# A change to a kernel

A Trainium2 kernel in raw Bass. Each change is traced through the code before it is run; then its result is given, and at the end why.

## The inputs

From the reference program:

~~~python
kernel_name = 'mk_conv_preact_d4_conv_nchw64_r2_d1e8b8'
~~~

The reference program's inputs, by name, type and shape:

~~~text
x: float32 [32, 32, 32, 32]
L0_conv_Wg: float32 [32, 8]
L0_conv_bg: float32 [8]
L0_conv_Wexp: float32 [8, 32, 32, 3, 3]
L0_conv_bexp: float32 [8, 32]
L1_conv_w_route: float32 [4, 32]
L1_conv_b_route: float32 [4]
L1_conv_w_experts: float32 [4, 32, 32, 3, 3]
L2_conv_codebook: float32 [512, 32]
L3_conv_w_grid: float32 [18, 32]
L3_conv_b_grid: float32 [18]
L3_conv_w_conv: float32 [32, 32, 3, 3]
~~~

## The kernel

This version passes the check below. Parts that the changes do not touch are left out, as marked.

~~~python
from contextlib import ExitStack
import numpy as np
import concourse.bass as bass
from concourse import mybir
ALU = mybir.AluOpType
ACT = mybir.ActivationFunctionType
AX = mybir.AxisListType
F32 = mybir.dt.float32
I32 = mybir.dt.int32
U32 = mybir.dt.uint32
BF16 = mybir.dt.bfloat16
F16 = mybir.dt.float16
B, C, H, W = 32, 32, 32, 32
PIX = H * W
IMG = 4
GROUPS = B // IMG
P = IMG * C
PS = 8
NV = H // PS + 1
PATCHES = NV * NV
WIN = PS + 2
G0 = NV * PS + 2
WROW = WIN * WIN
CUT = PS * WIN
E0 = 8
HALF = 4
ROWN = NV * PS * PS
E1 = 4
G1 = W + 2
TAPS = 9
CODES = 512
CCH = CODES // 128
TILES = PIX // 128
CORN = 4
TROWS = 9 * 128
XP3 = TROWS + G1 + 2
ROW = TAPS * CORN * C
TC = TAPS * C
EPS = 1e-5
AHEAD = 3
STORED_AHEAD = 16 * (IMG + 1)
WHOLE = float(3 << 22)
PARTS = 3
INPUTS = ["x", "Wg", "bg", "Wexp", "bexp", "w_route", "b_route", "w_mix", "codebook", "codebook_t",
          "w_grid", "b_grid", "w_conv", "ident", "pick_expert", "sum_experts", "same_image",
          "code_iota", "first_rank", "grid"]
def build(nc, A, out):
    ctx = ExitStack()
    with ctx:
        def sb(name, shape, dt=F32):
            return ctx.enter_context(nc.sbuf_tensor(name, shape, dt))
        def bank(name):
            return ctx.enter_context(nc.psum_tensor(name, [128, 512], F32))
        def sem(name):
            return ctx.enter_context(nc.semaphore(name))
# ... lines 56 to 119 left out
        NK = IMG * TILES * TAPS
# ... lines 121 to 132 left out
        PP = [P0, P1, P2, P3, P4]
        SCORES = [P0, P1, P3, P5]
        win_dram = nc.dram_tensor("windows", [IMG, C * PATCHES, WROW], F32).ap()
        sum_dram = nc.dram_tensor("window_means", [IMG, C * PATCHES], F32).ap()
        y_dram = nc.dram_tensor("y_patches", [IMG, C * PATCHES, PS * PS], F32).ap()
        table = [nc.dram_tensor(f"cells_{i}", [TROWS, CORN * C], F32).ap() for i in range(IMG)]
# ... lines 139 to 206 left out
        def schedule(eng, front, image_tiles):
            front(0, None)
            with eng.Fori(0, GROUPS - 1) as g:
                front(g + 1, g)
            for i in range(IMG):
                image_tiles(GROUPS - 1, i)
# ... lines 213 to 228 left out
            def store(b, i):
                if b is None:
                    return
                sp.wait_ge(fin_ready, IMG * b + i + 1)
                sp.wait_ge(stored, 16 * (IMG * b + i) + STORED_AHEAD)
                rows = A["out"].rearrange("(n p) m -> n p m", p=C)
                sp.dma_start(rows[bass.ds(IMG * b + i, 1)].rearrange("n p m -> (n p) m"),
                             fin[C * i:C * (i + 1), :]).then_inc(stored, 16)
# ... lines 237 to 273 left out
                def shift(i):
                    if i >= 2:
                        sp.wait_ge(cells_t, IMG * g + i - 1)
                    for q in range(CORN):
                        f = (q // 2) * G1 + q % 2
                        sp.dma_start(xs3[C * q:C * (q + 1), i % 2, :],
                                     xp3[C * i:C * (i + 1), f:f + TROWS]).then_inc(xs3_loaded[i % 2], 16)
                def write_table(i):
                    sp.wait_ge(cells_sb, 3 * (IMG * g + i + 1))
                    sp.sem_inc(sp_passed, 1)
                    if not isinstance(g, int):
                        sp.wait_ge(samp_ready, TILES * (IMG * (g - 1) + i + 1))
                        sp.sem_inc(sp_passed, 1)
                    sp.dma_start(table[i].rearrange("(n p) c -> p n c", p=128),
                                 cells.rearrange("p (n c) -> p n c", c=128)).then_inc(tabled[i], 16)
                sp.wait_ge(xn3_ready, g + 1)
                shift(0)
                shift(1)
                for i in range(IMG):
                    write_table(i)
                    if i + 2 < IMG:
                        shift(i + 2)
                    if i == 0:
                        store(b, 2)
                store(b, 3)
            schedule(sp, front, store)
            sp.wait_ge(stored, 16 * B + STORED_AHEAD)
        @block.gpsimd
        def _(pool):
            for i in range(IMG):
                r = slice(C * i, C * (i + 1))
                pool.dma_start(wmix[r], A["w_mix"]).then_inc(loaded_later, 16)
                pool.dma_start(wroute[r], A["w_route"]).then_inc(loaded_later, 16)
            pool.dma_start(broute[:], A["b_route"].partition_broadcast(128)).then_inc(loaded_later, 16)
            pool.dma_start(cb2[0:C, :], A["codebook_t"]).then_inc(loaded_later, 16)
            pool.dma_start(codes[:].rearrange("p (k c) -> p k c", c=C),
                          A["codebook"].rearrange("(k p) c -> p k c", p=128)).then_inc(loaded_later, 16)
            pool.dma_start(iota_f, A["code_iota"]).then_inc(loaded_later, 16)
            pool.dma_start(bgrid[:], A["b_grid"].partition_broadcast(128)).then_inc(loaded_later, 16)
            for r in range(3):
                n = min(128, TC - 128 * r)
                pool.dma_start(wc[0:n, r, :], A["w_conv"][128 * r:128 * r + n, :]).then_inc(loaded_later, 16)
            def seen(n):
                pool.wait_ge(gathered[n % 2], 16 * TAPS * (TILES * IMG // 2 * g + n // 2 + 1))
                pool.sem_inc(tile_ready, 1)
            with pool.Fori(0, GROUPS) as g:
                for i in range(IMG):
                    pool.wait_ge(tabled[i], 16 * (g + 1))
                    for t in range(TILES):
                        n = TILES * i + t
                        pool.wait_ge(granted, IMG * TILES * g + n + 1)
                        pool.sem_inc(pool_passed, 1)
                        for k in range(TAPS):
                            pool.indirect_dma_start(
                                ring[:, t, CORN * C * k:CORN * C * (k + 1)], None, table[i],
                                bass.IndirectOffsetOnAxis(ap=idx[:, i, t, k:k + 1], axis=0),
                            ).then_inc(gathered[t % 2], 16)
                        if n > 0:
                            seen(n - 1)
                seen(IMG * TILES - 1)
        @block.scalar
        def _(act):
            act.sem_inc(relu_done, AHEAD)
            act.sem_inc(turned_sb, AHEAD)
            act.sem_inc(yc_done, AHEAD)
            act.sem_inc(result_sb, AHEAD)
            def load_x(g):
                act.wait_ge(x3_ready, g)
                act.dma_start(xres[:], A["x"].rearrange("(g p) n -> g p n", p=P)[bass.ds(g, 1)]
                             .rearrange("g p n -> (g p) n")).then_inc(x_loaded, 16)
            def root(g, n):
                act.wait_ge(var_ready, 4 * g + n + 1)
                act.activation(sd[:], ve[:], ACT.Sqrt).then_inc(sd_ready, 1)
            def front(g, b):
                load_x(g)
                clear(b, 0)
                tiles(b, 0, 0, 1)
                root(g, 0)
                act.wait_ge(diff_ready, g + 1)
                act.activation(lg[:, 2], lg[:, 1], ACT.Exp).then_inc(exp_ready, 1)
                tiles(b, 0, 1, 6)
                def relu(v, i):
                    n = IMG * (NV * g + v) + i
                    for h in range(2):
                        act.wait_ge(conv0_done, 2 * n + h + 1)
                        act.activation(ex0[:, i, h, :], PP[2 * (i % 2) + h][:, 0:ROWN], ACT.Relu,
                                       bias=bexp[:, h:h + 1]).then_inc(relu_done, 1)
                def sums(v):
                    act.wait_ge(sum0_done, NV * g + v + 1 + AHEAD)
                    act.copy(yc[:, bass.ds(v * ROWN, ROWN)], P4[:, 0:ROWN]).then_inc(yc_done, 1)
                def row(v, i, t):
                    relu(v, 0)
                    relu(v, 1)
                    copy_samples(b, i, t)
                    relu(v, 2)
                    copy_samples(b, i, t + 1)
                    copy_result(b, i, t)
                    relu(v, 3)
                    copy_result(b, i, t + 1)
                row(0, 0, 6)
                for i in range(IMG):
                    act.wait_ge(win_out[i], 16 * (g + 1))
                clear(b, 1)
                with act.Fori(1, NV) as v:
                    sums(v - 1)
                    row(v, 1, 2 * v - 2)
                sums(NV - 1)
                clear(b, 2)
                tiles(b, 2, 0, 3)
                root(g, 1)
                act.wait_ge(z_ready, g + 1)
                act.activation(sm1[:, 2, :], sm1[:, 1, :], ACT.Exp, scale=-1.0).then_inc(ez_ready, 1)
                tiles(b, 2, 3, 5)
                root(g, 2)
                act.wait_ge(xn2_ready, g + 1)
                def stage(t, i):
                    n = IMG * (TILES * g + t) + i
                    act.wait_ge(score_done, n - 3 + AHEAD)
                    act.copy(xs2[0:C, i, :], xn2[C * i:C * (i + 1), bass.ds(128 * t, 128)]
                             ).then_inc(staged2, 1)
                def turn(t, i):
                    n = IMG * (TILES * g + t) + i
                    act.wait_ge(turned, n + 1 + AHEAD)
                    act.wait_ge(q_done, n - 1 + AHEAD)
                    act.copy(onehot_t[:, i % 2, :], P2[:, :]).then_inc(turned_sb, 1)
                def codes_out(t):
                    act.wait_ge(q_done, IMG * (TILES * g + t + 1) + AHEAD)
                    act.copy(qx[:, bass.ds(t, 1), :].rearrange("p a c -> p (a c)"), P4[:, 0:128]).then_inc(qx_ready, 1)
                def body(t, first, last):
                    for i in range(IMG):
                        if not last:
                            stage(t + 1, i)
                        turn(t, i)
                        if i == 0 and first:
                            tiles(b, 2, 5, 6)
                        if i == 1 and not first:
                            codes_out(t - 1)
                for i in range(IMG):
                    stage(0, i)
                body(0, True, False)
                with act.Fori(1, TILES - 1) as t:
                    body(t, False, False)
                body(TILES - 1, False, True)
                codes_out(TILES - 1)
                tiles(b, 2, 6, 8)
                root(g, 3)
                act.wait_ge(xn3_ready, g + 1)
                act.copy(xn2[:].rearrange("p (h w) -> p h w", w=W),
                         xp3[:, 0:G1 * G1].rearrange("p (h w) -> p h w", w=G1)[:, 1:H + 1, 1:W + 1]
                         ).then_inc(flat3_ready, 1)
                clear(b, 3)
                tiles(b, 3, 0, 1)
                def cells_copy(i):
                    for b in range(3):
                        act.wait_ge(cells_t, IMG * g + i + 1)
                        if b == 0:
                            if i > 0:
                                act.wait_ge(tabled[i - 1], 16 * (g + 1))
                            else:
                                act.wait_ge(tabled[IMG - 1], 16 * g)
                        m = 512 if b < 2 else 128
                        act.copy(cells[:, 512 * b:512 * b + m], PP[2 + b][:, 0:m]).then_inc(cells_sb, 1)
                cells_copy(0)
                cells_copy(1)
                tiles(b, 3, 1, 3)
                cells_copy(2)
                tiles(b, 3, 3, 6)
                cells_copy(3)
                tiles(b, 3, 6, 8)
            def clear(b, i):
                if b is not None:
                    act.wait_ge(stored, 16 * (IMG * (b - 1) + i + 1) + STORED_AHEAD)
                    act.sem_inc(act_passed, 1)
            def copy_samples(b, i, t):
                if b is None:
                    return
                n = TILES * (IMG * b + i) + t
                act.wait_ge(samp_turned, n + 1 + AHEAD)
                act.wait_ge(conv3_done, n + AHEAD)
                act.copy(samp_t[:, 0:2, :], PT[:, 0:256].rearrange("p (r n) -> p r n", r=2)).then_inc(samp_sb, 1)
                act.copy(samp_t[0:C, 2, :], PT[0:C, 256:384]).then_inc(samp_sb, 1)
            def copy_result(b, i, t):
                if b is None:
                    return
                r = slice(C * i, C * (i + 1))
                act.wait_ge(conv3_done, TILES * (IMG * b + i) + t + 1 + AHEAD)
                act.copy(fin[r, bass.ds(128 * t, 128)], PO[r, 0:128]).then_inc(result_sb, 1)
            def tiles(b, i, first, end):
                for t in range(first, end):
                    copy_samples(b, i, t)
                    if t > first:
                        copy_result(b, i, t - 1)
                copy_result(b, i, end - 1)
            def image_tiles(b, i):
                clear(b, i)
                copy_samples(b, i, 0)
                with act.Fori(1, TILES) as t:
                    copy_samples(b, i, t)
                    copy_result(b, i, t - 1)
                copy_result(b, i, TILES - 1)
            schedule(act, front, image_tiles)
        @block.vector
        def _(dve):
# ... lines 477 to 500 left out
            def prepare():
                for t in (xp1[:], xp3[:], bd1[:], xs2[:], cb2[C:2 * C, :], cb2[2 * C:, :]):
                    dve.memset(t, 0.0)
                dve.drain()
                dve.memset(xs2[C:C + 1, :, :], 1.0)
                dve.memset(negone[:], -1.0)
                dve.wait_ge(loaded_later, LOADS_LATER)
                dve.tensor_copy(iota[:], iota_f)
                dve.tensor_copy(ident_b[:], ident[:])
                g = grid[:].rearrange("p a (t k) -> p a t k", k=TAPS)
                bias = bgrid[:].rearrange("p (k a) -> p a k", a=2).unsqueeze(2)
                dve.tensor_tensor(g, g, bias.broadcast_to([128, 2, TILES, TAPS]), ALU.add)
                for k in range(PARTS):
                    dve.tensor_copy(codes_b[:, k, :], codes[:] if k == 0 else codes_rest)
                    dve.drain()
                    if k < PARTS - 1:
                        dve.tensor_tensor(codes_rest, codes[:] if k == 0 else codes_rest, codes_b[:, k, :],
                                          ALU.subtract)
                        dve.drain()
                dve.tensor_tensor(cbsq, cb2[0:C, :], cb2[0:C, :], ALU.mult).then_inc(sq_ready, 1)
                dve.wait_ge(norms_ready, 1)
                dve.tensor_copy(cb2[C:C + 1, :], P5[C:C + 1, :])
                dve.tensor_scalar(cb2[0:C, :], cb2[0:C, :], 2.0, None, ALU.mult)
            def front(g, b):
                tiles(b, 0, 0, 1)
                dve.wait_ge(x_loaded, 16 * (g + 1))
                grid0 = xp0[:].rearrange("p (h w) -> p h w", w=G0)
                norm(g, 0, xres[:], grid0[:, 1:H + 1, 1:W + 1])
                dve.drain()
                a = xp0[:]
                dve.tensor_reduce(rowsum[:], bass.AP(a.tensor, a.offset, [a.ap[0], [G0, G0], [PS, NV], [1, WIN]]),
                                  AX.X, ALU.add)
                dve.drain()
                a = rowsum[:]
                dve.tensor_reduce(wsum[:].rearrange("p (v h) -> p v h", h=NV),
                                  bass.AP(a.tensor, a.offset, [a.ap[0], [PS * NV, NV], [1, NV], [NV, WIN]]),
                                  AX.X, ALU.add)
                dve.drain()
                dve.tensor_scalar(wsum[:], wsum[:], 1.0 / (WIN * WIN), None, ALU.mult).then_inc(wsum_ready, 1)
                for v in range(NV):
                    a = grid0[:, PS * v:PS * v + WIN, :]
                    m = dve.tensor_copy(win[:, NV * v:NV * (v + 1), :].rearrange("p n (r q) -> p n r q", q=WIN),
                                        bass.AP(a.tensor, a.offset, [a.ap[0], [PS, NV], [G0, WIN], [1, WIN]]))
                m.then_inc(win_ready, 1)
                if b is None:
                    dve.wait_ge(loaded, LOADS)
                dve.wait_ge(feat_turned, g + 1)
                dve.tensor_copy(feat_t[:], P0[:, 128:128 + PATCHES]).then_inc(feat_sb, 1)
                dve.wait_ge(logit_ready, g + 1)
                dve.tensor_tensor(lg[:, 0], P0[0:PATCHES, 0:IMG * E0].rearrange("p (i e) -> p i e", i=IMG),
                                  bg[:], ALU.add)
                dve.drain()
                dve.tensor_reduce(mx[:, 0], lg[:, 0], AX.X, ALU.max)
                dve.drain()
                def per_image(t):
                    return t.unsqueeze(2).broadcast_to([PATCHES, IMG, E0])
                dve.tensor_tensor(lg[:, 1], lg[:, 0], per_image(mx[:, 0]), ALU.subtract).then_inc(diff_ready, 1)
                dve.tensor_tensor(lg[:, 3], lg[:, 0], per_image(mx[:, 0]), ALU.is_equal)
                dve.drain()
                dve.tensor_tensor(lg[:, 3], lg[:, 3], rank[:], ALU.mult)
                dve.drain()
                dve.tensor_reduce(mx[:, 1], lg[:, 3], AX.X, ALU.max)
                dve.drain()
                dve.tensor_tensor(lg[:, 4], lg[:, 3], per_image(mx[:, 1]), ALU.is_equal)
                dve.wait_ge(exp_ready, g + 1)
                dve.tensor_reduce(mx[:, 2], lg[:, 2], AX.X, ALU.add)
                dve.drain()
                dve.reciprocal(mx[:, 1], mx[:, 2])
                dve.drain()
                dve.tensor_tensor(lg[:, 5], lg[:, 4], per_image(mx[:, 1]), ALU.mult).then_inc(route_ready, 1)
                dve.wait_ge(route_t, g + 1)
                dve.tensor_copy(rt_t[:], P0[0:IMG * E0, 64:64 + PATCHES]).then_inc(route_t_sb, 1)
                dve.wait_ge(route_b, g + 1)
                dve.tensor_copy(rtb[:], P1[:, 0:2 * IMG * PATCHES].rearrange("p (k n) -> p k n", n=PATCHES)
                                ).then_inc(route_ready, 1)
                if b is None:
                    prepare()
                tiles(b, 0, 1, 6)
                dve.drain()
                def gate(v, i):
                    n = IMG * (NV * g + v) + i
                    dve.wait_ge(relu_done, 2 * (n + 1) + AHEAD)
                    e = ex0[:, i].rearrange("p h (n s) -> p h n s", s=PS * PS)
                    r = rtb[:, 2 * i:2 * i + 2, bass.ds(NV * v, NV)].unsqueeze(3)
                    dve.tensor_tensor(e, e, r.broadcast_to([128, 2, NV, PS * PS]), ALU.mult).then_inc(gated, 1)
                def row(v, i, t):
                    samples(b, i, t)
                    gate(v, 0)
                    gate(v, 1)
                    samples(b, i, t + 1)
                    gate(v, 2)
                    gate(v, 3)
                row(0, 0, 6)
                with dve.Fori(1, NV) as v:
                    row(v, 1, 2 * v - 2)
                tiles(b, 2, 0, 3)
                add_x(b, 0)
                add_x(b, 1)
                dve.wait_ge(y_in, 16 * IMG * (g + 1))
                for v in range(H // PS):
                    x = xres[:, PS * W * v:PS * W * (v + 1)].rearrange("p (r h q) -> p r h q", r=PS, q=PS)
                    y = yb[:, ROWN * v:ROWN * v + PS * PS * (W // PS)].rearrange("p (h r q) -> p r h q", r=PS, q=PS)
                    dve.tensor_tensor(x, x, y, ALU.add)
                dve.drain()
                grid1 = xp1[:].rearrange("p (h w) -> p h w", w=G1)[:, 1:H + 1, 1:W + 1]
                norm(g, 1, xres[:], grid1)
                dve.drain()
                dve.tensor_reduce(sm1[:, 0, 0:1], grid1, AX.XY, ALU.add)
                dve.drain()
                dve.tensor_scalar(sm1[:, 3, :], wroute[:], sm1[:, 0, 0:1], 1.0 / PIX, ALU.mult, ALU.mult
                                  ).then_inc(pooled, 1)
                dve.wait_ge(rlog_ready, g + 1)
                dve.tensor_tensor(sm1[:, 1, :], P0[:, 0:E1], broute[:], ALU.add).then_inc(z_ready, 1)
                dve.wait_ge(ez_ready, g + 1)
                dve.tensor_scalar(sm1[:, 2, :], sm1[:, 2, :], 1.0, None, ALU.add)
                dve.drain()
                dve.reciprocal(sm1[:, 0, :], sm1[:, 2, :])
                dve.drain()
                dve.tensor_scalar(mix[:], wmix[:, 0, :], sm1[:, 0, 0:1], None, ALU.mult)
                for e in range(1, E1):
                    dve.drain()
                    dve.scalar_tensor_tensor(out=mix[:], in0=wmix[:, e, :], scalar=sm1[:, 0, e:e + 1], in1=mix[:],
                                             op0=ALU.mult, op1=ALU.add)
                dve.drain()
                for i in range(IMG):
                    r = slice(C * i, C * (i + 1))
                    dve.tensor_copy(bd1[r, :, r], mix[r, :].rearrange("p (k o) -> p k o", o=C)).then_inc(bd_ready, 1)
                tiles(b, 2, 3, 5)
                for h in range(2):
                    dve.wait_ge(conv1_done, 2 * g + h + 1)
                    x = xres[:, 512 * h:512 * (h + 1)]
                    dve.tensor_tensor(x, x, PP[1 + h][:, :], ALU.add).then_inc(x2_ready, 1)
                dve.drain()
                dve.wait_ge(off_done, g)
                norm(g, 2, xres[:], xn2[:]).then_inc(xn2_ready, 1)
                def pair_of_units(t, i):
                    n = IMG * (TILES * g + t) + i
                    for j in range(2):
                        dve.wait_ge(score_done, n + j + 1 + AHEAD)
                        dve.sem_inc(dve_passed, 1)
                        dve.max(top[:, j, :], SCORES[i + j][:, :])
                    dve.drain()
                    for j in range(2):
                        dve.max_index(code[:, j, :], top[:, j, :], SCORES[i + j][:, :])
                    dve.drain()
                    for j in range(2):
                        dve.wait_ge(turned, n + j - 1 + AHEAD)
                        dve.tensor_scalar(onehot[:, j, :], iota[:], code[:, j, 0:1], None, ALU.is_equal
                                          ).then_inc(onehot_ready, 1)
                tiles(b, 2, 5, 6)
                with dve.Fori(0, TILES) as t:
                    pair_of_units(t, 0)
                    pair_of_units(t, 2)
                tiles(b, 2, 6, 8)
                for h in range(2):
                    c = slice(512 * h, 512 * (h + 1))
                    dve.wait_ge(qx_turned, 2 * g + h + 1)
                    dve.tensor_tensor(q2[:, c], PP[h][:, :], xn2[:, c], ALU.subtract)
                if b is not None:
                    add_x(b, 2)
                    dve.tensor_copy(xlast[P - C:P, :], xfin[P - C:P, :])
                dve.drain()
                dve.tensor_tensor(q2[:], q2[:], xn2[:], ALU.add)
                dve.drain()
                dve.tensor_tensor(xfin[:], xres[:], q2[:], ALU.add).then_inc(x3_ready, 1)
                dve.drain()
                dve.wait_ge(xs3_loaded[1], 16 * CORN * IMG // 2 * g)
                norm(g, 3, xfin[:], xp3[:, 0:G1 * G1].rearrange("p (h w) -> p h w", w=G1)[:, 1:H + 1, 1:W + 1]
                     ).then_inc(xn3_ready, 1)
                if b is not None:
                    dve.tensor_copy(wlast[:], wq[:, IMG - 1])
                    dve.drain()
                samples(b, 3, 0, grant=False)
                dve.wait_ge(off_done, g + 1)
                ht = TILES // 2
                for h in range(2):
                    for a in range(2):
                        src = PP[h][:, 0:ht * IMG * 2 * TAPS].rearrange(
                            "p (t i k a) -> p a i t k", t=ht, i=IMG, a=2)[:, a]
                        dst = pos[:, a].rearrange("p i (t k) -> p i t k", k=TAPS)[:, :, ht * h:ht * (h + 1), :]
                        at = grid[:, a].rearrange("p (t k) -> p t k", k=TAPS)[:, ht * h:ht * (h + 1)].unsqueeze(1)
                        dve.tensor_tensor(dst, src, at.broadcast_to([128, IMG, ht, TAPS]), ALU.add)
                dve.drain()
                p = pos[:].rearrange("p a i n -> p (a i n)")
                f = cell[:].rearrange("p a n -> p (a n)")
                o = over[:].rearrange("p a n -> p (a n)")
                dve.tensor_scalar(p, p, (W - 1) / 2, (W - 1) / 2 + 1, ALU.mult, ALU.add)
                dve.drain()
                dve.tensor_scalar(p, p, 0.0, float(W + 1), ALU.max, ALU.min)
                dve.drain()
                dve.tensor_scalar(f, p, float(W), WHOLE, ALU.min, ALU.add)
                dve.drain()
                dve.scalar_tensor_tensor(out=o, in0=f, scalar=WHOLE, in1=p, op0=ALU.subtract, op1=ALU.is_gt)
                dve.drain()
                dve.scalar_tensor_tensor(out=f, in0=f, scalar=WHOLE, in1=o, op0=ALU.subtract, op1=ALU.subtract)
                dve.drain()
                dve.tensor_tensor(p, p, f, ALU.subtract)
                def indices(i, j):
                    n = TILES * TAPS
                    dve.scalar_tensor_tensor(out=idx[:, i:j].rearrange("p i t k -> p (i t k)"),
                                             in0=cell[:, 1, n * i:n * j], scalar=float(G1), in1=cell[:, 0, n * i:n * j],
                                             op0=ALU.mult, op1=ALU.add)
                indices(0, IMG if b is None else IMG - 1)
                dve.drain()
                dve.tensor_scalar(o, p, -1.0, 1.0, ALU.mult, ALU.add)
                dve.drain()
                far = pos[:].rearrange("p a i n -> p a (i n)")
                for q in range(CORN):
                    wy = (far if q // 2 else over)[:, 1]
                    wx = (far if q % 2 else over)[:, 0]
                    dve.tensor_tensor(wq[:].rearrange("p i t (k q) -> p (i t k) q", q=CORN)[:, :, q], wx, wy, ALU.mult)
                dve.drain()
                dve.sem_inc(granted, TILES if b is None else 1)
                tiles(b, 3, 1, TILES)
                if b is not None:
                    indices(IMG - 1, IMG)
                    add_x(b, 3)
            def samples(b, i, t, grant=True):
                if b is None:
                    return
                n = TILES * (IMG * b + i) + t
                dve.wait_ge(tile_ready, n + 1)
                s = ring[:, bass.ds(t, 1), :].rearrange("p a (n c) -> p (a n) c", c=C)
                w = wlast[:, bass.ds(t, 1)] if i == IMG - 1 and not isinstance(b, int) else wq[:, i, bass.ds(t, 1)]
                w = w.rearrange("p a n -> p (a n)").unsqueeze(2)
                dve.tensor_tensor(s, s, w.broadcast_to([128, TAPS * CORN, C]), ALU.mult)
                dve.drain()
                s = ring[:, bass.ds(t, 1), :].rearrange("p a (k y n) -> p (a k) y n", k=TAPS, y=2)
                m = dve.tensor_tensor(pair[:].rearrange("p k x c -> p k (x c)"), s[:, :, 0], s[:, :, 1], ALU.add)
                if grant:
                    m.then_inc(granted, 1)
                dve.drain()
                dve.wait_ge(samp_turned, n + AHEAD)
                dve.tensor_tensor(samp[:].rearrange("p (k c) -> p k c", c=C), pair[:, :, 0], pair[:, :, 1],
                                  ALU.add).then_inc(samp_ready, 1)
            def add_x(b, i):
                if b is None:
                    return
                dve.wait_ge(result_sb, TILES * (IMG * b + i + 1) + AHEAD)
                src = xlast if i == IMG - 1 and not isinstance(b, int) else xfin
                r = slice(C * i, C * (i + 1))
                dve.tensor_tensor(fin[r, :], fin[r, :], src[r, :], ALU.add).then_inc(fin_ready, 1)
            def tiles(b, i, first, end):
                for t in range(first, end):
                    samples(b, i, t)
            def image_tiles(b, i):
                with dve.Fori(0, TILES) as t:
                    samples(b, i, t)
                add_x(b, i)
            schedule(dve, front, image_tiles)
        @block.tensor
        def _(pe):
            pe.sem_inc(sum0_done, AHEAD)
            pe.sem_inc(score_done, AHEAD)
            pe.sem_inc(q_done, AHEAD)
            pe.sem_inc(turned, AHEAD)
            pe.sem_inc(samp_turned, AHEAD)
            pe.sem_inc(conv3_done, AHEAD)
            def front(g, b):
                tiles(b, 0, 0, 1)
                pe.wait_ge(feat_loaded, 16 * (g + 1))
                pe.sem_inc(pe_passed, 1)
                if b is None:
                    pe.wait_ge(loaded, LOADS)
                pe.transpose(P0[:, 128:128 + PATCHES], feat[:], ident[0:PATCHES, 0:PATCHES]).then_inc(feat_turned, 1)
                pe.wait_ge(feat_sb, g + 1)
                pe.matmul(P0[0:PATCHES, 0:IMG * E0], feat_t[:], wg[:], start=True, stop=True).then_inc(logit_ready, 1)
                pe.wait_ge(route_ready, 2 * g + 1)
                pe.sem_inc(pe_passed, 1)
                pe.transpose(P0[0:IMG * E0, 64:64 + PATCHES], lg[:, 5].rearrange("p i e -> p (i e)"),
                             ident[0:PATCHES, 0:PATCHES]).then_inc(route_t, 1)
                pe.wait_ge(route_t_sb, g + 1)
                pe.wait_ge(cells_sb, 3 * IMG * g)
                for k in range(2 * IMG):
                    m = pe.matmul(P1[:, PATCHES * k:PATCHES * (k + 1)], pick[:, k, :], rt_t[:], start=True, stop=True)
                m.then_inc(route_b, 1)
                if b is None:
                    pe.wait_ge(sq_ready, 1)
                    pe.matmul(P5[C:C + 1, :], negone[:], cbsq, start=True, stop=True).then_inc(norms_ready, 1)
                tiles(b, 0, 1, 6)
                pe.wait_ge(xs0_loaded, 16 * 3 * IMG * (g + 1))
                pe.sem_inc(pe_passed, 1)
                pe.wait_ge(route_ready, 2 * g + 2)
                pe.sem_inc(pe_passed, 1)
                def conv(v, i):
                    n = IMG * (NV * g + v) + i
                    pe.wait_ge(relu_done, 2 * (n - 1) + AHEAD)
                    for h in range(2):
                        for dx in range(3):
                            a = xs0[:, i, bass.ds(NV * v, NV), dx:CUT]
                            a = bass.AP(a.tensor, a.offset, [a.ap[0], [CUT, NV], [WIN, PS], [1, PS]])
                            m = pe.matmul(PP[2 * (i % 2) + h][:, 0:ROWN], w0[:, dx, h, :], a,
                                          start=(dx == 0), stop=(dx == 2))
                        m.then_inc(conv0_done, 1)
                def add_up(v):
                    pe.wait_ge(gated, IMG * (NV * g + v + 1))
                    pe.wait_ge(yc_done, NV * g + v + AHEAD)
                    for h in range(2):
                        for i in range(IMG):
                            m = pe.matmul(P4[C * i:C * (i + 1), 0:ROWN], sume[:], ex0[:, i, h, :],
                                          start=(h == 0), stop=(h == 1))
                    m.then_inc(sum0_done, 1)
                def row(v, i, t):
                    conv(v, 0)
                    if not isinstance(v, int):
                        add_up(v - 1)
                    conv(v, 1)
                    turn_samples(b, i, t)
                    conv(v, 2)
                    convolve(b, i, t)
                    turn_samples(b, i, t + 1)
                    conv(v, 3)
                    convolve(b, i, t + 1)
                row(0, 0, 6)
                with pe.Fori(1, NV) as v:
                    row(v, 1, 2 * v - 2)
                add_up(NV - 1)
                tiles(b, 2, 0, 3)
                pe.wait_ge(pooled, g + 1)
                pe.matmul(P0[:, 0:E1], same[:], sm1[:, 3, :], start=True, stop=True).then_inc(rlog_ready, 1)
                pe.wait_ge(bd_ready, IMG * (g + 1))
                grid1 = xp1[:].rearrange("p (h w) -> p h w", w=G1)
                for h in range(2):
                    for k in range(TAPS):
                        y = H // 2 * h + k // 3
                        m = pe.matmul(PP[1 + h][:, :], bd1[:, k, :], grid1[:, y:y + H // 2, k % 3:k % 3 + W],
                                      start=(k == 0), stop=(k == TAPS - 1))
                        if k == TAPS // 2:
                            turn_samples(b, 2, 3 + h)
                    m.then_inc(conv1_done, 1)
                    convolve(b, 2, 3 + h)
                pe.wait_ge(x2_ready, 2 * (g + 1))
                def scores(t, i):
                    n = IMG * (TILES * g + t) + i
                    pe.wait_ge(staged2, n + 1)
                    pe.wait_ge(onehot_ready, n - 3 + AHEAD)
                    pe.matmul(SCORES[i][:, :], xs2[:, i, :], cb2[:], start=True, stop=True).then_inc(score_done, 1)
                def turn(t, i):
                    n = IMG * (TILES * g + t) + i
                    pe.wait_ge(onehot_ready, n + 1 + AHEAD)
                    pe.wait_ge(turned_sb, n + AHEAD)
                    for c in range(CCH):
                        m = pe.matmul(P2[:, 128 * c:128 * (c + 1)], onehot[:, i % 2, 128 * c:128 * (c + 1)],
                                      ident_b[:], start=True, stop=True)
                    m.then_inc(turned, 1)
                def pick_code(t, i):
                    n = IMG * (TILES * g + t) + i
                    pe.wait_ge(turned_sb, n + 1 + AHEAD)
                    if i == 0:
                        pe.wait_ge(qx_ready, TILES * g + t)
                    for c in range(CCH):
                        for k in range(PARTS):
                            m = pe.matmul(P4[:, C * i:C * (i + 1)], onehot_t[:, i % 2, 128 * c:128 * (c + 1)],
                                          codes_b[:, k, C * c:C * (c + 1)],
                                          start=(c == 0 and k == 0), stop=(c == CCH - 1 and k == PARTS - 1))
                    m.then_inc(q_done, 1)
                def body(t, first):
                    for i in range(IMG):
                        scores(t, i)
                        if i == 3 or not first:
                            turn(t if i == 3 else t - 1, (i - 3) % IMG)
                        if not first:
                            pick_code(t - 1, i)
                body(0, True)
                tiles(b, 2, 5, 6)
                with pe.Fori(1, TILES) as t:
                    body(t, False)
                for t in range(TILES):
                    if t == 0:
                        pe.wait_ge(qx_ready, TILES * g + 4)
                    if t == 4:
                        for i in range(IMG):
                            if i < IMG - 1:
                                turn(TILES - 1, i + 1)
                            pick_code(TILES - 1, i)
                        pe.wait_ge(qx_ready, TILES * (g + 1))
                    m = pe.transpose(PP[t // 4][:, 128 * (t % 4):128 * (t % 4 + 1)], qx[:, t, :], ident[:])
                    if t % 4 == 3:
                        m.then_inc(qx_turned, 1)
                tiles(b, 2, 6, 8)
                pe.wait_ge(flat3_ready, g + 1)
                ht = TILES // 2
                for t in range(TILES):
                    n = IMG * 2 * TAPS
                    m = pe.matmul(PP[t // ht][:, n * (t % ht):n * (t % ht + 1)],
                                  xn2[:, 128 * t:128 * (t + 1)], wgrid[:], start=True, stop=True)
                m.then_inc(off_done, 1)
                tiles(b, 3, 0, 1)
                def table_t(i):
                    pe.wait_ge(xs3_loaded[i % 2], 16 * CORN * (IMG // 2 * g + i // 2 + 1))
                    pe.wait_ge(cells_sb, 3 * (IMG * g + i))
                    for c in range(TROWS // 128):
                        m = pe.transpose(PP[2 + c // 4][:, 128 * (c % 4):128 * (c % 4 + 1)],
                                         xs3[:, i % 2, 128 * c:128 * (c + 1)], ident[:])
                    m.then_inc(cells_t, 1)
                table_t(0)
                table_t(1)
                tiles(b, 3, 1, 3)
                table_t(2)
                tiles(b, 3, 3, 6)
                table_t(3)
                tiles(b, 3, 6, 8)
            def convolve(b, i, t):
                if b is None:
                    return
                n = TILES * (IMG * b + i) + t
                pe.wait_ge(samp_sb, 2 * (n + 1))
                pe.wait_ge(result_sb, n + AHEAD)
                for r in range(3):
                    k = min(128, TC - 128 * r)
                    m = pe.matmul(PO[C * i:C * (i + 1), 0:128], wc[0:k, r, :], samp_t[0:k, r, :],
                                  start=(r == 0), stop=(r == 2))
                m.then_inc(conv3_done, 1)
            def turn_samples(b, i, t):
                if b is None:
                    return
                pe.wait_ge(samp_ready, TILES * (IMG * b + i) + t + 1)
                for r in range(3):
                    k = min(128, TC - 128 * r)
                    m = pe.transpose(PT[0:k, 128 * r:128 * (r + 1)], samp[:, 128 * r:128 * r + k], ident[:])
                m.then_inc(samp_turned, 1)
            def tiles(b, i, first, end):
                for t in range(first, end):
                    if t > first:
                        convolve(b, i, t - 1)
                    turn_samples(b, i, t)
                convolve(b, i, end - 1)
            def image_tiles(b, i):
                turn_samples(b, i, 0)
                with pe.Fori(1, TILES) as t:
                    convolve(b, i, t - 1)
                    turn_samples(b, i, t)
                convolve(b, i, TILES - 1)
            schedule(pe, front, image_tiles)
LOADS = 16 * (9 + 2 * IMG)
LOADS_LATER = 16 * (2 * IMG + 5 + 3)
def constants():
# ... lines 938 to 951 left out
    return {
        "ident": np.eye(128, dtype=f),
        "pick_expert": pick,
        "sum_experts": np.tile(np.eye(C, dtype=f), (HALF, 1)),
        "same_image": np.kron(np.eye(IMG, dtype=f), np.ones((C, C), f)),
        "code_iota": np.tile(np.arange(CODES, dtype=f), (128, 1)),
        "first_rank": np.tile(np.arange(E0, 0, -1, dtype=f), (PATCHES, IMG, 1)),
        "grid": grid.reshape(128, 2, TILES * TAPS),
    }
def kernel(**inputs):
# ... lines 962 to 982 left out
    aps = {k: nc.dram_tensor(f"in_{k}", arrays[f"in_{k}"].shape, mybir.dt.from_np(arrays[f"in_{k}"].dtype),
                             kind="ExternalInput").ap() for k in INPUTS}
    aps["out"] = nc.dram_tensor("out", (B * C, PIX), F32, kind="ExternalOutput").ap()
# ... lines 986 to 989 left out
~~~

## The check

Each version is built for the chip and then run in the instruction-level simulator with its race detector on. The run must end, and the outputs must be finite and agree with the reference within bounds. A version can fail by a data race, a semaphore race, a deadlock, NaN or inf, wrong values, a read of memory that it has not written, or a refusal by the build. The simulator fills memory that was never written with NaN and refuses most reads of bytes that still belong to an earlier tile.

## Change 1, to the kernel above

~~~diff
--- before.py
+++ after.py
@@ -379,11 +379,11 @@
                     row(v, 1, 2 * v - 2)
                 sums(NV - 1)
                 clear(b, 2)
-                tiles(b, 2, 0, 3)
+                tiles(b, 2, 0, 2)
                 root(g, 1)
                 act.wait_ge(z_ready, g + 1)
                 act.activation(sm1[:, 2, :], sm1[:, 1, :], ACT.Exp, scale=-1.0).then_inc(ez_ready, 1)
-                tiles(b, 2, 3, 5)
+                tiles(b, 2, 2, 4)
                 root(g, 2)
                 act.wait_ge(xn2_ready, g + 1)
                 def stage(t, i):
@@ -410,6 +410,7 @@
                             codes_out(t - 1)
                 for i in range(IMG):
                     stage(0, i)
+                tiles(b, 2, 4, 5)
                 body(0, True, False)
                 with act.Fori(1, TILES - 1) as t:
                     body(t, False, False)
@@ -593,7 +594,7 @@
                 row(0, 0, 6)
                 with dve.Fori(1, NV) as v:
                     row(v, 1, 2 * v - 2)
-                tiles(b, 2, 0, 3)
+                tiles(b, 2, 0, 2)
                 add_x(b, 0)
                 add_x(b, 1)
                 dve.wait_ge(y_in, 16 * IMG * (g + 1))
@@ -625,7 +626,7 @@
                 for i in range(IMG):
                     r = slice(C * i, C * (i + 1))
                     dve.tensor_copy(bd1[r, :, r], mix[r, :].rearrange("p (k o) -> p k o", o=C)).then_inc(bd_ready, 1)
-                tiles(b, 2, 3, 5)
+                tiles(b, 2, 2, 4)
                 for h in range(2):
                     dve.wait_ge(conv1_done, 2 * g + h + 1)
                     x = xres[:, 512 * h:512 * (h + 1)]
@@ -647,7 +648,7 @@
                         dve.wait_ge(turned, n + j - 1 + AHEAD)
                         dve.tensor_scalar(onehot[:, j, :], iota[:], code[:, j, 0:1], None, ALU.is_equal
                                           ).then_inc(onehot_ready, 1)
-                tiles(b, 2, 5, 6)
+                tiles(b, 2, 4, 6)
                 with dve.Fori(0, TILES) as t:
                     pair_of_units(t, 0)
                     pair_of_units(t, 2)
@@ -815,7 +816,7 @@
                 with pe.Fori(1, NV) as v:
                     row(v, 1, 2 * v - 2)
                 add_up(NV - 1)
-                tiles(b, 2, 0, 3)
+                tiles(b, 2, 0, 2)
                 pe.wait_ge(pooled, g + 1)
                 pe.matmul(P0[:, 0:E1], same[:], sm1[:, 3, :], start=True, stop=True).then_inc(rlog_ready, 1)
                 pe.wait_ge(bd_ready, IMG * (g + 1))
@@ -826,9 +827,9 @@
                         m = pe.matmul(PP[1 + h][:, :], bd1[:, k, :], grid1[:, y:y + H // 2, k % 3:k % 3 + W],
                                       start=(k == 0), stop=(k == TAPS - 1))
                         if k == TAPS // 2:
-                            turn_samples(b, 2, 3 + h)
+                            turn_samples(b, 2, 2 + h)
                     m.then_inc(conv1_done, 1)
-                    convolve(b, 2, 3 + h)
+                    convolve(b, 2, 2 + h)
                 pe.wait_ge(x2_ready, 2 * (g + 1))
                 def scores(t, i):
                     n = IMG * (TILES * g + t) + i
@@ -861,6 +862,7 @@
                             turn(t if i == 3 else t - 1, (i - 3) % IMG)
                         if not first:
                             pick_code(t - 1, i)
+                tiles(b, 2, 4, 5)
                 body(0, True)
                 tiles(b, 2, 5, 6)
                 with pe.Fori(1, TILES) as t:
~~~

### Trace

1. Hunks, in order.
- ACT, after `clear(b, 2)`: `tiles(b, 2, 0, 3)` becomes `0, 2`, and `tiles(b, 2, 3, 5)` becomes `2, 4`. Touches `samp_t`, PT, PO, `fin`, `samp_sb`, `result_sb`.
- ACT: new `tiles(b, 2, 4, 5)` after the four `stage(0, i)` and before `body(0, True, False)`.
- DVE: `0, 3` becomes `0, 2`; `3, 5` becomes `2, 4`; `5, 6` becomes `4, 6`. Touches `ring`, `pair`, `samp`, `granted`, `samp_ready`.
- PE: `0, 3` becomes `0, 2`; inside conv1 the tiles `3 + h` become `2 + h`; new `tiles(b, 2, 4, 5)` before `body(0, True)`. Touches PT, PO, `samp_turned`, `conv3_done`.

2. Coverage of image 2 per engine.
- ACT: 0,1 | 2,3 | 4 | 5 (in `body`) | 6,7.
- DVE: 0,1 | 2,3 | 4,5 | 6,7.
- PE: 0,1 | 2 (h=0), 3 (h=1) | 4 | 5 | 6,7.

Each engine takes every tile once, in rising order. All counts derive from `n = TILES * (IMG * b + i) + t`, so for b=0 the tiles are n=16..23 and each threshold meets its own increment. A skipped or doubled tile is excluded by these lists.

3. First segment, tiles 16 and 17. PE runs turn16, convolve16, turn17, convolve17. ACT runs samples16, samples17, result16, result17. ACT's second sample copy waits `conv3_done >= 17 + 3`, met by convolve16 with the seed of 3. PE's convolve17 waits `samp_sb >= 36` and `result_sb >= 17 + 3`. ACT copies samples17 and then result16, and the latter needs only convolve16. No cycle. DVE samples17 waits `samp_turned >= 20`, which turn16 gives.

4. Does DVE's `add_x(b, 1)` need anything moved? It waits `result_sb >= 8*2 + 3 = 19`, that is, 16 results. All of image 1 was handled in `row`, with v=1..4 giving t=0..7. The condition holds whichever tiles of image 2 have run. Its operands are rows 32..63 of `fin`, while image 2 writes rows 64..95.

5. Middle segment inside conv1. DVE issues the `bd1` copies, then samples18 and samples19. PE waits `bd_ready`, runs k=0..4 of h=0 into P1, then turn18, which waits `samp_ready >= 19`. DVE samples18 waits `samp_turned >= 18 + 3`, met by turn17. PE finishes k=5..8, increments `conv1_done`, and runs convolve18 after ACT's samples18 copy. ACT reaches that copy after its Exp, which depends on `z_ready`; DVE issued that before the `bd1` work, so ACT is not held. For h=1, turn19 waits samples19, whose wait `samp_turned >= 22` is met by turn18. Then convolve19 waits `result_sb >= 19 + 3`. ACT's order is samples18, samples19, result18, so result18 stands behind samples19, which waits turn19 and convolve18. Both precede convolve19 on PE. Closed by `pe.wait_ge(result_sb, n + AHEAD)` standing after turn19.

6. Can the transposes disturb the open group in P1 or P2? The bank assignment of PT and PO is in left-out lines, so their identity is not guessed. The hunk changes only which tile index runs there. PT, PO, and the P1/P2 matmuls remain the same operands at the same point, so no new pair of banks arises inside conv1.

7. Entry to tile 20. DVE, after samples19, waits `conv1_done` 2g+1 and 2g+2. PE raises both before convolve19. DVE adds P1 and P2 into `xres`, increments `x2_ready`, and enters `norm(g, 2, ...)`. Its body is left out, but its square root comes from ACT's `root(g, 2)`. ACT gets there after result19, which needs convolve19. PE runs convolve19 before waiting on `x2_ready`, so it does not depend on the norm. The chain proceeds.

8. Is there a cycle at the new place? PE passes `x2_ready`, then turn20 waits `samp_ready >= 21`. DVE produces it after `xn2_ready`, waiting only on `tile_ready >= 21` and `samp_turned >= 23` (turn19). ACT passes `xn2_ready` and executes `stage(0, 0..3)`. For i=3 this waits `score_done >= 32g + 3 - 3 + AHEAD`, all scores of earlier groups. It needs no score of the current group, so PE standing at turn20 does not block it. ACT then copies samples20, PE convolves, and ACT copies result20. PE enters `body(0, True)`.

9. Does DVE hold the one-hot work too long? DVE now runs samples20 and samples21 before `pair_of_units(0, 0)`. samples21 waits `samp_turned >= 21 + 3`, met by turn20, which stands before `body(0, True)`. Had turn20 come after that body, PE's `turn(0, 0)` would wait for `onehot_ready` while DVE waited for turn20; the new PE line prevents it. turn21 follows the body as before, and ACT's samples21 stands after `turn(0, 0)` on ACT. PE issues that turn in the body at i=3, then reaches tile 21. DVE's pair (0,0) needs two scores and its pair (0,2) four, all issued before or within that body without ACT's tile 21. ACT's `stage(1, 0)` waits one score of the current group, also available. This order closes.

10. Gather supply. `tile_ready` for tile 20 comes from `seen(20)`, after Pool issues tile 21, which needs `granted >= 22`. A front with b=None grants 8 (later ones 1, with image 3 tile 0 ungranted), and each sample adds one. After samples0..19 the total is 28. samples21 needs tile 22 issued, `granted >= 23`, also held. For the tiles of image 2, the ring slot for t is rewritten only after the `granted` increment on the instruction that reads it into `pair`.

11. Buffer reuse around the moved tiles.
- `samp`: DVE's write of tile 21 follows completed turn20 by semaphore.
- PT: turn20 overwrites what ACT read for tile 19. Convolve19 had waited `samp_sb >= 40`, so the reads are complete.
- `samp_t`: ACT's write for 20 waits `conv3_done >= 23`, convolve19 complete.
- PO: convolve20 waits `result_sb >= 23`, so result19 is out; ACT and PE do not touch it together.
- `pair`: samples21 writes it after the `dve.drain()` that follows the product, so the previous read has ended.

12. New neighbours. On PE, convolve20 precedes `SCORES[0]`. The DVE reads of P1 that those scores overwrite are ordered by `pe.wait_ge(x2_ready, 2 * (g + 1))`, still earlier in PE's program order. On ACT, the four `xs2` copies touch no buffer of the tile copies, and each carries its own `staged2` increment. On DVE, `norm`'s `xn2` write precedes samples20, with no common bytes in the printed operands.

13. Edges. With b=None every helper returns and group 0 keeps its old stream. The last group goes through `image_tiles`, untouched. SP's `write_table` waits on `samp_ready` totals per image, all of image 2 being complete by DVE's later tiles 6,7. `clear(b, 2)` still precedes ACT's first write to those `fin` rows.

14. Weighing. The shift is applied alike to three engines, with seeds and thresholds by tile number. The riskiest access is DVE's write of `samp` for tile 21 ahead of the one-hot pairs, together with the deadlock it might cause. It closes on `dve.wait_ge(samp_turned, n + AHEAD)`, met by the new PE `tiles(b, 2, 4, 5)` before `body(0, True)`. No failure is found; the forecast is that the version passes.

Verdict before the run: it passes the check (chance of passing: 94 in 100).

### Result

The version passed the check.

## Why change 1 passed

A near version deadlocked:

~~~text
DeadlockException: Deadlock detected!
simulate(): machine quiescent with 6 timeline(s) still parked — deadlock:
  Core 0: DVE waits for PE, PE waits for DVE.
  The program has branches, so an instruction said to be still to come may never run.
  Core 0: DVE is stuck at I-3429 (TensorTensor, kernel.py:736): samp_turned (Sem169) is 23 and must be >= 24. PE I-4334 (Matmult, kernel.py:923) adds 1 on each pass of its loop, and PE is stuck in that loop at I-4855; 33 more instructions would add to it.
[cut]
~~~

From that version to this one (the hunks that bear on the fault; 6 others are left out):

~~~diff
--- before.py
+++ after.py
@@ -407,9 +406,10 @@
                         turn(t, i)
                         if i == 0 and first:
-                            tiles(b, 2, 4, 6)
+                            tiles(b, 2, 5, 6)
                         if i == 1 and not first:
                             codes_out(t - 1)
                 for i in range(IMG):
                     stage(0, i)
+                tiles(b, 2, 4, 5)
                 body(0, True, False)
                 with act.Fori(1, TILES - 1) as t:
@@ -865,6 +863,7 @@
                         if not first:
                             pick_code(t - 1, i)
+                tiles(b, 2, 4, 5)
                 body(0, True)
-                tiles(b, 2, 4, 6)
+                tiles(b, 2, 5, 6)
                 with pe.Fori(1, TILES) as t:
                     body(t, False)
~~~

The change could most easily break where DVE runs `tiles(b, 2, 4, 6)` before its first `pair_of_units`. For b = 0, DVE's sample for tile 21 waits `samp_turned >= 21 + 3 = 24`, which needs PE's turn of tile 20. The new PE line `tiles(b, 2, 4, 5)` stands before `body(0, True)`, so that turn is issued without any one-hot result. ACT has the matching `tiles(b, 2, 4, 5)` before its own body, so convolve 20 gets its samples too. Tile 21's own turn may follow the body, because DVE need not wait for it before the pairs.

The near version had the same DVE order, but PE ran `body(0, True)` first and `tiles(b, 2, 4, 6)` after. Its message shows the wait: `samp_turned` is 23 (seed 3 plus tiles 0 to 19) and must be 24. The printed text does not name PE's wait at I-4855. It is likely the `onehot_ready` wait of `turn(0, 0)`, reached at i = 3 of the body, whose increments come from the pairs behind DVE's stuck sample.

The deciding rule comes from the code: each engine's stream must place a producer ahead of any wait that depends on its result. The message confirms the cycle.

The trace in hindsight. The forecast was right. Step 9 decided it: it built the near version's deadlock in advance, with PE's `turn(0, 0)` waiting for `onehot_ready` and DVE waiting for turn20, and closed it with the moved PE line. Recounted for b = 0: `samp_turned` 24 for tile 21, `samp_sb` 40 for convolve19, `conv3_done` 23 for samples20, and 8 + 20 = 28 grants against the 23 needed. Step 6 rested on the left-out assignment of PT and PO, and step 7 on the left-out body of `norm`. Step 9's thresholds assume a seed of `onehot_ready` that is not printed. The pass settles these doubts for the simulator's check. A chip run is not run.

To carry over. When software-pipelined tiles are moved ahead of another loop on one engine, find the last moved tile's wait and check that the engine it waits for issues the needed step before that engine waits on the loop's results.
